# A change to a kernel

A Trainium2 kernel in raw Bass. Each change is traced through the code before it is run; then its result is given, and at the end why.

## The inputs

From the reference program:

~~~python
kernel_name = 'mk_prb_d1_jaxref_r4_178fbd'
_drawn_inputs = setup_inputs
def setup_inputs(seed: int=0):
    np.random.seed(seed)
    _w = jnp.asarray
    def _L0_attn_setup():
        import jax, jax.numpy as jnp
        import numpy as np
        B, T, DM = (4, 512, 256)
        H, DK, DV = (16, 64, 64)
        key = jax.random.key(seed)
        ks = jax.random.split(key, 6)
        s = 0.02
        x = jax.random.normal(ks[0], (B, T, DM), dtype=jnp.float32)
        Wq = jax.random.normal(ks[1], (H, DM, DK), dtype=jnp.float32) * s
        Wk = jax.random.normal(ks[2], (H, DM, DK), dtype=jnp.float32) * s
        Wv = jax.random.normal(ks[3], (H, DM, DV), dtype=jnp.float32) * s
        Wo = jax.random.normal(ks[4], (H * DV, DM), dtype=jnp.float32) * s
        bo = jnp.zeros((DM,), dtype=jnp.float32)
        return {'x': x, 'Wq': Wq, 'Wk': Wk, 'Wv': Wv, 'Wo': Wo, 'bo': bo}
    _L0_attn_in = _L0_attn_setup()
    def _L0_ffn_setup():
        import jax, jax.numpy as jnp
        import numpy as np
        B, S, D = (2, 512, 256)
        I = 128
        E = 16
        TOP_K = 2
        def _mlp(x, wg, wu, wd):
            return jnp.einsum('bsi,id->bsd', jax.nn.silu(x @ wg) * (x @ wu), wd)
        key = jax.random.key(seed)
        ks = jax.random.split(key, 10)
        sc_d = 1.0 / np.sqrt(D)
        sc_i = 1.0 / np.sqrt(I)
        return {'x': jax.random.normal(ks[0], (B, S, D), dtype=jnp.float32), 'gate_w': jax.random.normal(ks[1], (D, E), dtype=jnp.float32) * sc_d, 'gate_b': jnp.zeros((E,), dtype=jnp.float32), 'shared_wg': jax.random.normal(ks[2], (D, I), dtype=jnp.float32) * sc_d, 'shared_wu': jax.random.normal(ks[3], (D, I), dtype=jnp.float32) * sc_d, 'shared_wd': jax.random.normal(ks[4], (I, D), dtype=jnp.float32) * sc_i, 'experts_wg': jax.random.normal(ks[5], (E, D, I), dtype=jnp.float32) * sc_d, 'experts_wu': jax.random.normal(ks[6], (E, D, I), dtype=jnp.float32) * sc_d, 'experts_wd': jax.random.normal(ks[7], (E, I, D), dtype=jnp.float32) * sc_i}
    _L0_ffn_in = _L0_ffn_setup()
    _d = {'L0_attn_x': _L0_attn_in['x'], 'L0_attn_Wq': _L0_attn_in['Wq'], 'L0_attn_Wk': _L0_attn_in['Wk'], 'L0_attn_Wv': _L0_attn_in['Wv'], 'L0_attn_Wo': _L0_attn_in['Wo'], 'L0_attn_bo': _L0_attn_in['bo'], 'L0_ffn_gate_w': _L0_ffn_in['gate_w'], 'L0_ffn_gate_b': _L0_ffn_in['gate_b'], 'L0_ffn_shared_wg': _L0_ffn_in['shared_wg'], 'L0_ffn_shared_wu': _L0_ffn_in['shared_wu'], 'L0_ffn_shared_wd': _L0_ffn_in['shared_wd'], 'L0_ffn_experts_wg': _L0_ffn_in['experts_wg'], 'L0_ffn_experts_wu': _L0_ffn_in['experts_wu'], 'L0_ffn_experts_wd': _L0_ffn_in['experts_wd']}
    _x0 = _d['L0_attn_x']
    _d['L0_attn_x'] = jax.random.normal(jax.random.fold_in(jax.random.key(seed), 1), (16, 512, 256), dtype=_x0.dtype)
    del _x0
    return _d
def setup_inputs(seed=0):
    import zlib
    import numpy as np
    out = dict(_drawn_inputs(seed))
    spreads = {'L0_attn_bo': (0.0, 0.379), 'L0_ffn_gate_b': (0.0, 0.1)}
    factors = {'L0_attn_Wq': 8.0, 'L0_attn_Wk': 8.0, 'L0_attn_Wv': 5.061, 'L0_attn_Wo': 5.084}
    for name, (base, spread) in spreads.items():
        noise = np.random.default_rng([zlib.crc32(name.encode()), seed]).standard_normal(out[name].shape)
        drawn = base * np.exp(spread * noise) if base else spread * noise
        out[name] = jnp.asarray(drawn.astype(out[name].dtype))
    for name, factor in factors.items():
        out[name] = (out[name] * factor).astype(out[name].dtype)
    return out
~~~

## The kernel

This version passes the check below. Parts that the changes do not touch are left out, as marked.

~~~python
from contextlib import ExitStack
import numpy as np
import concourse.bass as bass
from concourse import mybir
F32 = mybir.dt.float32
F32R = mybir.dt.float32r
BF16 = mybir.dt.bfloat16
I32 = mybir.dt.int32
ALU = mybir.AluOpType
ACT = mybir.ActivationFunctionType
AX = mybir.AxisListType
P = 128
B, T, D = 16, 512, 256
H, DK = 16, 64
E, FF = 16, 128
KD = D // P
QT = T // P
NTOK = B * T
TT = NTOK // P
PAIRS = H // 2
HALVES = 2
HI, LO = 0, 1
SCALE = DK ** -0.5
EPS = 1e-5
MASKED = 1e30
# ... lines 26 to 29 left out
WPART = KD * FF
# ... lines 31 to 38 left out
DOWN_COLS = slice(2 * WPART, 3 * WPART)
# ... lines 40 to 43 left out
def stage_a(nc, ins, dram, keep):
    begun = keep["begun"]
    with ExitStack() as ctx:
        def sb(name, shape, dt=F32):
            return ctx.enter_context(nc.sbuf_tensor("a_" + name, shape, dt))
        def pb(name, shape, dt=F32):
# ... lines 50 to 52 left out
        ident = keep["ident"]
# ... lines 54 to 78 left out
        before = sb("before", [P, P], BF16)
# ... lines 80 to 90 left out
        row = sb("row", [P, 1])
# ... lines 92 to 134 left out
        def stage_view(n):
            return staged[:, n * H * DK:(n + 1) * H * DK].rearrange("p (h d) -> p h d", h=H)
        loads = []
        for src, which in ((wq_src, 0), (wk_src, 1)):
# ... lines 139 to 144 left out
        loads.append((wo_src, staged[:, 6 * H * DK:6 * H * DK + PAIRS * D].rearrange("p (j n) -> p j n", j=PAIRS),
                      [wo[:, hl, :, :] for hl in range(2)]))
        with nc.Block() as block:
            @block.sync
            def _(sp):
# ... lines 150 to 168 left out
                for src, view, _ in loads:
                    sp.dma_start(view, src).then_inc(stage_loaded, DMA)
                for n, name in enumerate(("wg", "wu", "wd")):
                    src = ins["L0_ffn_shared_" + name]
                    to = shared_in[:, n * WPART:(n + 1) * WPART]
                    if n < 2:
                        to, src = to.rearrange("p (k f) -> p k f", k=KD), src.rearrange("(k p) f -> p k f", p=P)
                    sp.dma_start(to, src).then_inc(stage_loaded, DMA)
# ... lines 177 to 185 left out
            def _(pool):
# ... lines 187 to 195 left out
                pool.memset(ident[:, :], 0.0).then_inc(made, 1)
                pool.memset(keep["mask"][:, :], 0.0).then_inc(made, 1)
                pool.wait_ge(made, 7)
                pool.affine_select(out=before[:, :], in_=before[:, :], compare_op=ALU.is_gt, fill=0.0, base=0,
                                   pattern=[[1, P]], channel_multiplier=-1).then_inc(made, 1)
                pool.affine_select(out=ident[:, :], in_=ident[:, :], compare_op=ALU.not_equal, fill=1.0, base=0,
                                   pattern=[[-1, P]], channel_multiplier=1).then_inc(made, 1)
                pool.affine_select(out=keep["mask"][:, T - P:T], in_=keep["mask"][:, T - P:T], compare_op=ALU.is_ge,
                                   fill=MASKED, base=0, pattern=[[-1, P]], channel_multiplier=1).then_inc(made, 1)
# ... lines 205 to 207 left out
                for n, (_, view, parts) in enumerate(loads):
# ... lines 209 to 215 left out
            def _(act):
# ... lines 217 to 223 left out
                act.activation(keep["ident_r"][:, :], ident[:, :], ACT.Copy)
                act.activation(gate_w_split[:, HI, :, :], gate_w[:, :, :], ACT.Copy).then_inc(gw_hi, 1)
# ... lines 226 to 228 left out
                def split_xt(b, g, r):
                    act.wait_ge(xnt_stored[r], START + g * DMA)
                    for k in range(KD):
                        act.wait_ge(xt_ready, START + b * KD + k + 1)
                        act.activation(xnt[r][:, HI, k, :], xt_ps[r][:, k, :], ACT.Copy).then_inc(hi_done, 1)
# ... lines 234 to 254 left out
                queries = staged[:, 0:KD * H * DK]
                act.activation(queries, queries, ACT.Copy, scale=-SCALE).then_inc(scaled, 1)
                act.wait_ge(scaled, 1)
                for _, view, parts in loads:
                    src = view if len(parts[HI].shape) == 3 else view.rearrange("p (j h) d -> p j h d", h=2)
                    act.activation(parts[HI], src, ACT.Copy).then_inc(stage_hi, 1)
                act.activation(shared[:, HI, :], shared_in[:, :], ACT.Copy).then_inc(shared_hi, 1)
                act.wait_ge(zero_stored, ZERO_PARTS * DMA)
            @block.vector
            def _(dve):
# ... lines 265 to 267 left out
                def moments(b, loads, r):
                    dve.wait_ge(x_loaded[r], loads * DMA)
                    for q in range(QT):
                        last = dve.bn_stats(stats[r][:, q, :], x_in[r][:, q, :])
                    last.then_inc(step, 1)
                    wait_apart(dve, step, b + 1, begun)
                    for q in range(QT):
                        last = dve.bn_aggr(mean_var[r][:, q, :], stats[r][:, q, :])
                    last.then_inc(mean_done, 1)
                def normalise(b, loads, r, free):
# ... lines 278 to 283 left out
                    for q in range(QT):
                        last = dve.tensor_scalar(xn[r][:, q, :], x_in[r][:, q, :], mean_var[r][:, q, 0:1],
                                                 rstd[r][:, q:q + 1], ALU.subtract, ALU.mult)
                    last.then_inc(xn_done, 1)
# ... lines 288 to 338 left out
                half = TT // 2
                for n in range(2):
                    then(dve.tensor_copy(tile_sum[:, n * half:(n + 1) * half, :],
# ... lines 342 to 354 left out
                for n in range(2):
                    part = spots[:, n * half:(n + 1) * half, :]
# ... lines 357 to 368 left out
            def _(pe):
                pe.wait_ge(made, MADE)
                pe.wait_ge(gw_split, 1)
                with pe.Fori(0, B // 2) as g:
                    for r in range(2):
# ... lines 374 to 376 left out
                        for k in range(KD):
                            for q in range(QT):
                                last = pe.transpose(xt_ps[r][:, k, q * P:(q + 1) * P], xn[r][:, q, k * P:(k + 1) * P],
                                                    ident[:, :])
                            last.then_inc(xt_ready, 1)
# ... lines 382 to 384 left out
                        for k in range(KD):
                            for wa, xb in PASSES:
                                n += 1
                                last = pe.matmul(lg_ps[r][:, :], gate_w_split[:, wa, k, :], xnt[r][:, xb, k, :],
                                                 start=(n == 1), stop=(n == KD * len(PASSES)))
                        last.then_inc(lg_ready, 1)
                        wait_apart(pe, lt_out, START + g * 2, begun)
                        wait_apart(pe, lg_out, START + b + 1, begun)
                        for q in range(QT):
                            last = pe.transpose(lt_ps[r][:, q, 0:E], logits_t[r][:, q * P:(q + 1) * P], ident[0:E, 0:E])
                        last.then_inc(lt_ready, 1)
                pe.wait_ge(both_ready, 1)
                flat = both[:, :, :].rearrange("p t e -> p (t e)")
                for n in range(2):
                    pe.matmul(xt_ps[0][:, n, :], before[:, :], flat[:, n * T:(n + 1) * T], start=True, stop=True)
                    last = pe.matmul(xt_ps[1][:, n, :], ones_b[:, :], flat[:, n * T:(n + 1) * T], start=True, stop=True)
                last.then_inc(rank_ready, 1)
MADE = 13
def stage_b(nc, ins, dram, keep):
    begun = keep["begun"]
    with ExitStack() as ctx:
        def sb(name, shape, dt=F32):
            return ctx.enter_context(nc.sbuf_tensor("b_" + name, shape, dt))
        def pb(name, shape, dt=F32):
# ... lines 409 to 412 left out
        ident, w = keep["ident"], keep["shared"]
# ... lines 414 to 446 left out
        def round_of(g, r, ahead):
            return g + (r + ahead) // DEEP
        with nc.Block() as block:
            @block.sync
            def _(sp):
# ... lines 452 to 457 left out
                def pack(expert):
                    for n, name in enumerate(("wg", "wu", "wd")):
                        to = dram["experts"][bass.ds(expert, 2), :, n * WPART:(n + 1) * WPART]
                        src = ins["L0_ffn_experts_" + name][bass.ds(expert, 2), :, :]
                        for k in range(KD if n < 2 else 1):
                            part = (to[:, :, k * FF:(k + 1) * FF], src[:, k * P:(k + 1) * P, :]) if n < 2 else (to, src)
# ... lines 464 to 488 left out
            def _(pool):
# ... lines 490 to 505 left out
            def _(pe):
                def transposes(b, g, r):
                    pe.wait_ge(rows_loaded[r], (g + 1) * DMA)
                    pe.wait_ge(xt_done, START + b * KD)
                    for k in range(KD):
                        for q in range(QT):
                            last = pe.transpose(xt_ps[:, k, q * P:(q + 1) * P], rows[r][:, q, k * P:(k + 1) * P],
                                                ident[:, :])
                        last.then_inc(xt_ready, 1)
                def step(b, g, r, there):
                    pe.wait_ge(xt_done, START + (b + 1) * KD)
                    pe.wait_ge(hidden_done, START + b)
                    for to, cols in ((gate_ps[r % 2], gate_cols), (up_ps[r % 2], up_cols)):
                        n = 0
                        for k in range(KD):
                            for wa, xb in PASSES:
                                n += 1
                                last = pe.matmul(to[:, :], w[:, wa, cols(k)], xt[r % 2][:, xb, k, :], start=(n == 1),
                                                 stop=(n == KD * len(PASSES)))
                    last.then_inc(gu_ready, 1)
# ... lines 526 to 529 left out
                    for q in range(QT):
                        for n, (ha, wb) in enumerate(PASSES):
                            last = pe.matmul(y_ps[:, q, :], hs[r % 2][:, ha, q * P:(q + 1) * P], w[:, wb, DOWN_COLS],
                                             start=(n == 0), stop=(n == len(PASSES) - 1))
                    last.then_inc(y_ready, 1)
# ... lines 535 to 537 left out
            def _(act):
                def split_xt(b, r):
                    for k in range(KD):
                        act.wait_ge(xt_ready, b * KD + k + 1)
                        act.activation(xt[r % 2][:, HI, k, :], xt_ps[:, k, :], ACT.Copy).then_inc(xt_hi, 1)
                def step(b, g, r, there):
# ... lines 544 to 549 left out
                    act.activation(hs[r % 2][:, HI, :], hidden[r % 2][:, :], ACT.Copy).then_inc(hs_hi, 1)
# ... lines 551 to 553 left out
            def _(dve):
# ... lines 555 to 593 left out
def stage_c(nc, dram, keep):
    begun = keep["begun"]
    with ExitStack() as ctx:
        def sb(name, shape, dt=F32):
            return ctx.enter_context(nc.sbuf_tensor("c_" + name, shape, dt))
        def pb(name, shape, dt=F32):
# ... lines 600 to 604 left out
        ident = keep["ident_r"]
        row = [sb(f"row{r}", [P, 1], I32) for r in range(DEEP)]
# ... lines 607 to 636 left out
        def round_of(g, r, ahead):
            return g + (r + ahead) // DEEP
        with nc.Block() as block:
            @block.sync
            def _(sp):
# ... lines 642 to 659 left out
            def _(pool):
# ... lines 661 to 690 left out
            def _(pe):
                def tick(t, g, r, there):
                    if there(2):
# ... lines 694 to 697 left out
                        for k in range(KD):
                            for s in range(SUB):
                                last = pe.transpose(xt_ps[r % 2][:, k, s * P:(s + 1) * P].bitcast(F32R), x[h][:, s, k * P:(k + 1) * P],
                                                    ident[:, :])
                        last.then_inc(xt_ready, 1)
                    if there(1):
# ... lines 704 to 708 left out
                        for part, cols in enumerate((gate_cols, up_cols)):
                            n = 0
                            for k in range(KD):
                                for wa, xb in PASSES:
                                    n += 1
                                    last = pe.matmul(gu_ps[o][:, part, :], w[h][:, wa, cols(k)], xt[o][:, xb, k, :],
                                                     start=(n == 1), stop=(n == KD * len(PASSES)))
                        last.then_inc(gu_ready, 1)
                    if there(0):
# ... lines 718 to 720 left out
                        for s in range(SUB):
                            for n, (ha, wb) in enumerate(PASSES):
                                last = pe.matmul(y_ps[r % 2][:, s, :], hs[r % 2][:, ha, s * P:(s + 1) * P],
                                                 w[r][:, wb, DOWN_COLS], start=(n == 0), stop=(n == len(PASSES) - 1))
                        last.then_inc(y_ready, 1)
# ... lines 726 to 728 left out
            def _(act):
                def split_weights(g, r):
                    act.wait_ge(w_loaded[r], (g + 1) * DMA)
                    act.activation(w[r][:, HI, :], w_in[r][:, :], ACT.Copy).then_inc(w_hi, 1)
                def take_y(t, g, r):
                    act.wait_ge(y_ready, START + t + 1)
                    act.wait_ge(y_stored[r], START + g * DMA)
                    act.activation(y[r][:, :, :], y_ps[r % 2][:, :, :], ACT.Copy).then_inc(y_done, 1)
                def tick(t, g, r, there):
                    if there(2):
# ... lines 739 to 741 left out
                        act.activation(xt[r % 2][:, HI, :, :], xt_ps[r % 2][:, :, :], ACT.Copy).then_inc(xt_hi, 1)
# ... lines 743 to 751 left out
                    if there(1):
# ... lines 753 to 755 left out
                        act.activation(hs[o][:, HI, :], hidden[o][:, :], ACT.Copy).then_inc(hs_hi, 1)
# ... lines 757 to 760 left out
            def _(dve):
                def look_up(t, r):
                    dve.tensor_copy(row[r][:, :], keep["weight_row"][:, bass.ds(t, 1)]).then_inc(row_done, 1)
                def tick(t, g, r, there):
                    if there(0) and there(FETCH):
                        dve.wait_ge(w_loaded[(r + 2) % DEEP], (round_of(g, r, 2) + 1) * DMA)
                        look_up(t + FETCH, (r + FETCH) % DEEP)
                    if there(2):
                        dve.wait_ge(xt_hi, t + 3)
                        dve.tensor_tensor(xt[r % 2][:, LO, :, :], xt_ps[r % 2][:, :, :],
                                          xt[r % 2][:, HI, :, :].bitcast(F32), ALU.subtract).then_inc(xt_done, 1)
                    if there(1):
                        o = (r + 1) % 2
                        dve.wait_ge(tanh_done, t + 2)
                        dve.scalar_tensor_tensor(gated[o][:, :], tanh[o][:, :], 1.0, gu_ps[o][:, 0, :], ALU.add, ALU.mult
                                                 ).then_inc(gated_done, 1)
                        dve.wait_ge(gated_done, t + 2)
                        dve.scalar_tensor_tensor(hidden[o][:, :], gated[o][:, :], 0.5, gu_ps[o][:, 1, :], ALU.mult,
                                                 ALU.mult).then_inc(hidden_done, 1)
                    if there(0) and there(3):
                        split_down(t + 3, (r + 3) % DEEP)
                    if there(1):
                        dve.wait_ge(hs_hi, t + 2)
                        dve.tensor_tensor(hs[o][:, LO, :], hidden[o][:, :], hs[o][:, HI, :].bitcast(F32),
                                          ALU.subtract).then_inc(hs_done, 1)
                def split_down(t, r):
                    dve.wait_ge(w_hi, t + 1)
                    dve.tensor_tensor(w[r][:, LO, DOWN_COLS], w_in[r][:, DOWN_COLS], w[r][:, HI, DOWN_COLS].bitcast(F32),
                                      ALU.subtract).then_inc(down_split, 1)
                for t in range(FETCH):
                    if t >= DEEP:
                        dve.wait_ge(w_loaded[t % DEEP], DMA)
                    look_up(t, t % DEEP)
                for t in range(3):
                    split_down(t, t)
                ticks(dve, 2, tick)
def stage_d(nc, dram, keep, out):
    begun = keep["begun"]
    with ExitStack() as ctx:
        def sb(name, shape, dt=F32):
            return ctx.enter_context(nc.sbuf_tensor("d_" + name, shape, dt))
        def sem(name):
            return ctx.enter_context(nc.semaphore("d_" + name))
        ident, mask = keep["ident_r"], keep["mask"]
        wqk, wv, wo = keep["wqk"], keep["wv"], keep["wo"]
        xnt = [sb(f"xnt{r}", [P, HALVES, KD, T], F32R) for r in range(2)]
        ks = [[sb(f"ks{r}{hl}", [P, T], F32R) for hl in range(HALVES)] for r in range(2)]
        qs = [[sb(f"qs{r}{hl}", [P, T], F32R) for hl in range(HALVES)] for r in range(2)]
        v = [sb(f"v{r}", [P, QT, 2 * P]) for r in range(2)]
        probs_at = nc.sbuf_base
        probs = sb("probs", [P, QT, 2, T])
        moved = nc.alloc_sbuf_tensor_at("d_probs_moved", [P, QT, 2, T], F32R, offset=probs_at)
        probs_t = {3: sb("probs_t3", [P, 2, 4, P]), 1: sb("probs_t1", [P, 2, 2, P]), 20: sb("probs_t20", [P, 2, 4, P])}
        out_t = [[sb(f"out_t{r}{hl}", [P, PAIRS // 2, T], F32R) for hl in range(HALVES)] for r in range(2)]
        bias = sb("bias", [P, QT, 2])
        total = {31: sb("total31", [P, 4]), 20: sb("total20", [P, 4])}
        inverse = {31: sb("inverse31", [P, 4]), 20: sb("inverse20", [P, 4])}
        base = [sb(f"base{r}", [P, QT, D]) for r in range(2)]
        half_sum = sb("half_sum", [P, QT, D])
        summed = sb("summed", [P, QT, D])
        routed = sb("routed", [P, 2, QT, D])
        ring = [ctx.enter_context(nc.psum_tensor(f"d_bank{n}", [P, T], F32)) for n in range(8)]
        xnt_loaded = [sem(f"xnt_loaded{r}") for r in range(2)]
        base_loaded = [sem(f"base_loaded{r}") for r in range(2)]
        stored = sem("stored")
        p_ready, p_hi, p_out = sem("p_ready"), sem("p_hi"), sem("p_out")
        v_ready = sem("v_ready")
        v_out = [sem(f"v_out{r}") for r in range(2)]
        s_ready, s_out = sem("s_ready"), sem("s_out")
        exp_done, inverse_done, norm_done = sem("exp_done"), sem("inverse_done"), sem("norm_done")
        t_ready = sem("t_ready")
        t_out = [sem(f"t_out{r}") for r in range(2)]
        w_ready, w_hi, w_out = sem("w_ready"), sem("w_hi"), sem("w_out")
        o_ready, o_out = sem("o_ready"), sem("o_out")
        gathered = [sem(f"gathered{q}") for q in range(QT)]
        weighted, first_added, routed_added = sem("weighted"), sem("first_added"), sem("routed_added")
        out_d = out.rearrange("b (q p) d -> b p q d", p=P)
        UNITS = B * PAIRS
        STEPS = range(-2, UNITS + 4)
        GROUP = PAIRS // 2
# ... lines 841 to 847 stand in the diff
            if kind[0] == "s":
                return 0 <= u + 1 < UNITS
            if kind in "kqv":
                return u + 2 < UNITS
            return 4 <= u if kind == "o" else 0 <= u < UNITS
        def emptied(kind, r, u):
            if kind[0] == "t":
                return t_out[r], 3 * u + FILL[int(kind[1:])] + 1
            if kind[0] == "s":
                last = {"s3": 3, "s1": 1, "s20": 0}[kind]
                return s_out, 8 * (u + 1) + NTH[last, r] + 1
            if kind in "kq":
                return p_out, 2 * (u + 2) + "kq".index(kind) + 1
            if kind == "v":
                return v_out[u % 2], (u + 2) // 2 + 1
            return (o_out, u - 3) if kind == "o" else (w_out, u + 1)
        banks, held = {}, [None] * 8
        for u in STEPS:
            for n, kind in enumerate(ORDER):
                at = ((u + 2) * len(ORDER) + n) % 8
                if there(kind, u):
                    r = n % 2 if kind[0] in "st" else 0
                    banks[kind, r, u] = at, held[at] and emptied(*held[at])
                    held[at] = kind, r, u
        def bank(kind, u, r=0):
            return ring[banks[kind, r, u][0]]
        with nc.Block() as block:
            @block.sync
            def _(sp):
                def load_xnt(b):
                    for k in range(KD):
                        sp.dma_start(xnt[b % 2][:, :, k, :].bitcast(F32), dram["xnt"][b].rearrange(
                            "p (a k t) -> p a k t", a=HALVES, k=KD)[:, :, k, :]).then_inc(xnt_loaded[b % 2], DMA)
                def load_base(b):
                    sp.dma_start(base[b % 2][:, :, :], dram["base"][b]).then_inc(base_loaded[b % 2], DMA)
                for b in range(2):
                    load_xnt(b)
                    load_base(b)
                for b in range(B):
                    if b + 2 < B:
                        sp.wait_ge(p_ready, 2 * PAIRS * (b + 1))
                        sp.wait_ge(v_ready, PAIRS * (b + 1))
                        load_xnt(b + 2)
                        sp.wait_ge(o_out, b * PAIRS + GROUP)
                        load_base(b + 2)
                    sp.wait_ge(o_out, (b + 1) * PAIRS)
                    sp.dma_start(out_d[b], summed[:, :, :]).then_inc(stored, DMA)
                sp.wait_ge(stored, B * DMA)
            @block.tensor
            def _(pe):
                def take(kind, u, r=0):
                    at, free = banks[kind, r, u]
                    if free is not None:
                        pe.wait_ge(*free)
                    return ring[at]
                def project(kind, u):
                    to, n = take(kind, u), u + 2
                    pe.wait_ge(xnt_loaded[n // PAIRS % 2], (n // PAIRS // 2 + 1) * KD * DMA)
                    first = True
                    for k in range(KD):
                        for wa, xb in PASSES:
                            last = pe.matmul(to[:, :], wqk[:, n % PAIRS, "qk".index(kind), wa, k, :],
                                             xnt[n // PAIRS % 2][:, xb, k, :], start=first,
                                             stop=(k == KD - 1 and (wa, xb) == PASSES[-1]))
                            first = False
                    last.then_inc(p_ready, 1)
                def project_v(u):
                    to, n = take("v", u), (u + 2) // 2
                    b, cols = n // 4, slice(n % 4 * 2 * P, (n % 4 + 1) * 2 * P)
                    for t in range(2):
                        tok = u % 2 * 2 + t
                        for k in range(KD):
                            for xa, wb in PASSES:
                                last = pe.matmul(to[:, t * 2 * P:(t + 1) * 2 * P], xnt[b % 2][:, xa, k, tok * P:(tok + 1) * P],
                                                 wv[:, wb, k, cols], start=(k == 0 and (xa, wb) == PASSES[0]),
# ... lines 923 to 938 stand in the diff
                    pe.wait_ge(p_out, 2 * (u + 1) + 2)
                    for i, at in PARTS[fill]:
                        cols = (i + 1) * P
                        for n, (qa, kb) in enumerate(PASSES):
                            for h in range(2):
                                last = pe.matmul(to[h][:, at * P:at * P + cols], qs[r][qa][half(h), i * P:(i + 1) * P],
                                                 ks[r][kb][half(h), 0:cols], start=(n == 0), stop=(n == len(PASSES) - 1))
                    last.then_inc(s_ready, 1)
                def weigh(u):
                    to = take("w", u)
                    for r in range(2):
                        pe.wait_ge(t_out[r], 3 * u + 3)
                        pe.wait_ge(v_out[r], u // 2 + 1)
                    for fill, parts in PARTS.items():
                        for i, at in parts:
                            for j in range(i + 1):
                                for h in range(2):
                                    col = u % 2 * P + h * DK
                                    last = pe.matmul(to[half(h), i * P:(i + 1) * P], v[u // 2 % 2][:, j, col:col + DK],
                                                     probs_t[fill][:, h, at + j, :], start=(j == 0), stop=(j == i))
                    last.then_inc(w_ready, 1)
                def project_out(u):
                    to, g, q = take("o", u), (u - 4) // GROUP, (u - 4) % GROUP
                    pe.wait_ge(w_out, (g + 1) * GROUP)
                    for j in range(GROUP):
                        for n, (oa, wb) in enumerate(PASSES):
                            last = pe.matmul(to[:, 0:D], out_t[g % 2][oa][:, j, q * P:(q + 1) * P],
                                             wo[:, wb, g % 2 * GROUP + j, :], start=(j == 0 and n == 0),
                                             stop=(j == GROUP - 1 and n == len(PASSES) - 1))
                    last.then_inc(o_ready, 1)
                for u in STEPS:
                    attends = 0 <= u < UNITS
# ... lines 971 to 990 stand in the diff
            def _(act):
# ... lines 992 to 999 stand in the diff
                    part = probs[:, i, h, 0:(i + 1) * P]
                    act.activation(part, part, ACT.Exp, bias=bias[:, i, h:h + 1], scale=-1.0,
                                   accum_out=total[which][:, at % 4:at % 4 + 1]).then_inc(exp_done, 1)
                def split_projected(kind, u):
                    n = 2 * (u + 2) + "kq".index(kind)
                    act.wait_ge(p_ready, n + 1)
                    act.activation((ks if kind == "k" else qs)[u % 2][HI][:, :], bank(kind, u)[:, :], ACT.Copy
                                   ).then_inc(p_hi, 1)
                def take_v(u):
                    n = (u + 2) // 2
                    act.wait_ge(v_ready, 2 * n + 1)
                    act.activation(v[n % 2][:, 0:2, :].rearrange("p q n -> p (q n)"), bank("v", u)[:, :], ACT.Copy
                                   ).then_inc(v_out[0], 1)
                def split_out(u):
                    g = u // GROUP
                    act.wait_ge(w_ready, u + 1)
                    act.activation(out_t[g % 2][HI][:, u % GROUP, :], bank("w", u)[:, :], ACT.Copy).then_inc(w_hi, 1)
                for u in STEPS:
                    attends, ahead = 0 <= u < UNITS, there("s3", u)
                    if 0 <= u - 1 < UNITS:
                        split_out(u - 1)
# ... lines 1021 to 1044 stand in the diff
            def _(dve):
# ... lines 1046 to 1053 stand in the diff
                    dve.wait_ge(s_ready, 3 * (u + 1) + FILL[fill] + 1)
                    dve.tensor_tensor_reduce(out=probs[:, i, h, 0:cols], in0=bank(f"s{fill}", u, h)[:, at * P:at * P + cols],
                                             in1=mask[:, T - cols:T], scale=1.0, scalar=3e38, op0=ALU.add, op1=ALU.min,
                                             accum_out=bias[:, i, h:h + 1]).then_inc(s_out, 1)
                def invert(which, n):
                    dve.wait_ge(exp_done, 8 * n + (4 if which == 31 else 8))
                    dve.reciprocal(inverse[which][:, :], total[which][:, :]).then_inc(inverse_done, 1)
                def split_projected(kind, u):
                    n, to = 2 * (u + 2) + "kq".index(kind), (ks if kind == "k" else qs)[u % 2]
                    dve.wait_ge(p_hi, n + 1)
                    dve.tensor_tensor(to[LO][:, :], bank(kind, u)[:, :], to[HI][:, :].bitcast(F32), ALU.subtract
                                      ).then_inc(p_out, 1)
                def take_v(u):
                    n = (u + 2) // 2
                    dve.wait_ge(v_ready, 2 * n + 2)
                    dve.tensor_copy(v[n % 2][:, 2:4, :].rearrange("p q n -> p (q n)"), bank("v", u)[:, :]).then_inc(v_out[1], 1)
                def split_out(u):
                    to, j = out_t[u // GROUP % 2], u % GROUP
                    dve.wait_ge(w_hi, u + 1)
                    dve.tensor_tensor(to[LO][:, j, :], bank("w", u)[:, :], to[HI][:, j, :].bitcast(F32), ALU.subtract
                                      ).then_inc(w_out, 1)
                def add_out(u):
                    g, q = (u - 4) // GROUP, (u - 4) % GROUP
                    b = g // 2
                    if g % 2 == 0:
                        to, other = half_sum, base[b % 2]
                        dve.wait_ge(routed_added, b * QT + q + 1)
                    else:
                        to, other = summed, half_sum
                        if b:
                            dve.wait_ge(stored, b * DMA)
                        dve.wait_ge(o_out, u - 4)
                    dve.wait_ge(o_ready, u - 3)
                    dve.tensor_tensor(to[:, q, :], bank("o", u)[:, 0:D], other[:, q, :], ALU.add).then_inc(o_out, 1)
                for u in STEPS:
                    attends, ahead = 0 <= u < UNITS, there("s3", u)
                    if 0 <= u - 1 < UNITS:
                        split_out(u - 1)
# ... lines 1092 to 1120 stand in the diff
                def gather(b, q):
                    if b:
                        pool.wait_ge(routed_added, (b - 1) * QT + q + 1)
                    for n in range(2):
                        col = b * QT + q
                        pool.indirect_dma_start(
                            out=routed[:, n, q, :], out_offset=None, in_=dram["routed"][:, :],
                            in_offset=bass.IndirectOffsetOnAxis(ap=keep["slot"][n][:, col:col + 1], axis=0),
                            bounds_check=SLOTS - 1, oob_is_err=False).then_inc(gathered[q], DMA)
                def add_routed(b, q):
                    nth, col = b * QT + q, b * QT + q
                    pool.wait_ge(gathered[q], (b + 1) * 2 * DMA)
                    for n in range(2):
                        pool.tensor_scalar(routed[:, n, q, :], routed[:, n, q, :], keep["weight"][n][:, col:col + 1], 1.0,
                                           ALU.mult, ALU.mult).then_inc(weighted, 1)
                    pool.wait_ge(base_loaded[b % 2], (b // 2 + 1) * DMA)
                    pool.wait_ge(weighted, (nth + 1) * 2)
                    pool.tensor_tensor(base[b % 2][:, q, :], base[b % 2][:, q, :], routed[:, 0, q, :], ALU.add
                                       ).then_inc(first_added, 1)
                    pool.wait_ge(first_added, nth + 1)
                    pool.tensor_tensor(base[b % 2][:, q, :], base[b % 2][:, q, :], routed[:, 1, q, :], ALU.add
                                       ).then_inc(routed_added, 1)
                def normalise(i, h, n):
                    at, which = NTH[i, h], 31 if i in (3, 1) else 20
                    pool.wait_ge(inverse_done, 2 * n + 1 + at // 4)
                    part = probs[:, i, h, 0:(i + 1) * P]
                    pool.tensor_scalar(part, part, inverse[which][:, at % 4:at % 4 + 1], 1.0, ALU.mult, ALU.mult
                                       ).then_inc(norm_done, 1)
                for q in range(QT):
                    gather(0, q)
                for u in STEPS:
                    b, k = u // PAIRS, u % PAIRS
                    if there("s3", u):
                        for i in (3, 1):
                            for h in range(2):
                                normalise(i, h, u + 1)
                    if 0 <= u < UNITS:
                        if k < QT:
                            add_routed(b, k)
                        elif b + 1 < B:
                            gather(b + 1, k - QT)
                    if there("s20", u):
                        for i in (2, 0):
                            for h in range(2):
                                normalise(i, h, u + 1)
                for q in range(QT):
                    pool.wait_ge(gathered[q], B * 2 * DMA)
def program(nc, ins, out):
    with ExitStack() as ctx:
        def sb(name, shape, dt=F32):
            return ctx.enter_context(nc.sbuf_tensor(name, shape, dt))
        dram = {
            "xn": nc.dram_tensor("xn_rows", [B, P, QT, D], F32).ap(),
            "xnt": nc.dram_tensor("xnt_split", [B, P, HALVES * KD * T], F32).ap(),
            "base": nc.dram_tensor("base_rows", [B, P, QT, D], F32).ap(),
            "experts": nc.dram_tensor("expert_rows", [E, P, WROW], F32).ap(),
            "queued": nc.dram_tensor("queued_rows", [SLOTS, D], F32).ap(),
            "routed": nc.dram_tensor("routed_rows", [SLOTS, D], F32).ap(),
        }
        keep = {
            "begun": ctx.enter_context(nc.semaphore("begun")),
            "ident": sb("ident", [P, P]),
            "ident_r": sb("ident_r", [P, P], F32R),
            "mask": sb("mask", [P, T]),
            "wqk": sb("wqk_all", [P, PAIRS, 2, HALVES, KD, P], F32R),
            "wv": sb("wv_all", [P, HALVES, KD, H * DK], F32R),
            "wo": sb("wo_all", [P, HALVES, PAIRS, D], F32R),
            "shared": sb("shared_all", [P, HALVES, WROW], F32R),
            "weight": [sb(f"weight{n}", [P, TT]) for n in range(2)],
            "slot": [sb(f"slot{n}", [P, TT], I32) for n in range(2)],
            "weight_row": sb("weight_row", [P, SLOT_TILES], I32),
        }
        stage_a(nc, ins, dram, keep)
        stage_b(nc, ins, dram, keep)
        stage_c(nc, dram, keep)
        stage_d(nc, dram, keep, out)
NAMES = ["L0_attn_x", "L0_attn_Wq", "L0_attn_Wk", "L0_attn_Wv", "L0_attn_Wo", "L0_attn_bo", "L0_ffn_gate_w",
         "L0_ffn_gate_b", "L0_ffn_shared_wg", "L0_ffn_shared_wu", "L0_ffn_shared_wd", "L0_ffn_experts_wg",
# ... lines 1199 to 1212 left out
~~~

## The check

Each version is built for the chip and then run in the instruction-level simulator with its race detector on. The run must end, and the outputs must be finite and agree with the reference within bounds. A version can fail by a data race, a semaphore race, a deadlock, NaN or inf, wrong values, a read of memory that it has not written, or a refusal by the build. The simulator fills memory that was never written with NaN and refuses most reads of bytes that still belong to an earlier tile. The race detector takes semaphore waits and drains, with what follows from them, as order. Queue order serves between TensorE's matmuls and transposes, except in the row-tile case below; on another engine it does not order a compute instruction's write after an earlier compute instruction's read, whatever the distance. It also counts as data races, when nothing orders them, two engines on one PSUM bank and 32-partition quadrant, reads included; two matmuls from different row tiles of one tiling mode into one bank and quadrant; and two Pool instructions in which different Q7 cores both read or both write the same 16 partitions, the cores being counted from each operand's start partition. A wait on an engine's compute instruction covers its earlier compute instructions. Most reads of SBUF or PSUM bytes last written under another tensor's name are refused, padding included.

## Change 1, to the kernel above

~~~diff
--- before.py
+++ after.py
@@ -841,7 +841,7 @@
         NTH = {(3, 0): 0, (3, 1): 1, (1, 0): 2, (1, 1): 3, (2, 0): 4, (2, 1): 5, (0, 0): 6, (0, 1): 7}
         FILL = {3: 0, 1: 1, 20: 2}
         PARTS = {3: ((3, 0),), 1: ((1, 0),), 20: ((2, 0), (0, 3))}
-        ORDER = ("t3", "t3", "t1", "t1", "s3", "s3", "s1", "s1", "k", "v", "t20", "t20", "s20", "s20", "q", "o", "w")
+        ORDER = ("t3", "t3", "t1", "t1", "k", "v", "s3", "s3", "s1", "s1", "t20", "t20", "q", "o", "s20", "s20", "w")
         def half(r):
             return slice(r * DK, (r + 1) * DK)
         def there(kind, u):
@@ -923,16 +923,13 @@
                                                  stop=(k == KD - 1 and (xa, wb) == PASSES[-1]))
                     last.then_inc(v_ready, 1)
                 def transposes(fill, u):
-                    to = [take(f"t{fill}", u, r) for r in range(2)]
+                    to = [take(f"t{fill}", u, h) for h in range(2)]
                     pe.wait_ge(norm_done, 8 * u + NTH[PARTS[fill][-1][0], 1] + 1)
-                    slots = sum(i + 1 for i, _ in PARTS[fill])
                     for i, at in PARTS[fill]:
-                        for h in range(2):
-                            for j in range(i + 1):
-                                for r in range(2):
-                                    off = (h * slots + at + j) * DK
-                                    last = pe.transpose(to[r][:, off:off + DK].bitcast(F32R),
-                                                        moved[half(r), i, h, j * P:(j + 1) * P], ident[half(r), half(r)])
+                        for j in range(i + 1):
+                            for h in range(2):
+                                last = pe.transpose(to[h][:, (at + j) * P:(at + j + 1) * P].bitcast(F32R),
+                                                    moved[:, i, h, j * P:(j + 1) * P], ident[:, :])
                     last.then_inc(t_ready, 1)
                 def scores(fill, u):
                     to, r = [take(f"s{fill}", u, h) for h in range(2)], (u + 1) % 2
@@ -971,20 +968,20 @@
                     if attends:
                         transposes(3, u)
                         transposes(1, u)
+                    if there("k", u):
+                        project("k", u)
+                        project_v(u)
                     if there("s3", u):
                         scores(3, u)
                         scores(1, u)
-                    if there("k", u):
-                        project("k", u)
-                        project_v(u)
                     if attends:
                         transposes(20, u)
-                    if there("s20", u):
-                        scores(20, u)
                     if there("q", u):
                         project("q", u)
                     if there("o", u):
                         project_out(u)
+                    if there("s20", u):
+                        scores(20, u)
                     if attends:
                         weigh(u)
             @block.scalar
@@ -992,8 +989,8 @@
                 def take_probs(fill, u):
                     act.wait_ge(t_ready, 3 * u + FILL[fill] + 1)
                     slots = probs_t[fill].shape[2]
-                    act.activation(probs_t[fill][:, :, :, half(0)], bank(f"t{fill}", u)[:, 0:2 * slots * DK].rearrange(
-                        "p (h j n) -> p h j n", h=2, n=DK), ACT.Copy).then_inc(t_out[0], 1)
+                    act.activation(probs_t[fill][:, 0, :, :].rearrange("p j n -> p (j n)"),
+                                   bank(f"t{fill}", u)[:, 0:slots * P], ACT.Copy).then_inc(t_out[0], 1)
                 def exponential(i, h, n):
                     at, which = NTH[i, h], 31 if i in (3, 1) else 20
                     act.wait_ge(s_out, 8 * n + at + 1)
@@ -1021,24 +1018,22 @@
                     if attends:
                         take_probs(3, u)
                         take_probs(1, u)
+                    if there("k", u):
+                        split_projected("k", u)
+                    if there("v", u) and u % 2 == 0:
+                        take_v(u)
                     if ahead:
                         exponential(3, 0, u + 1)
-                    if there("k", u):
-                        split_projected("k", u)
-                    if ahead:
                         exponential(3, 1, u + 1)
                         exponential(1, 0, u + 1)
                         exponential(1, 1, u + 1)
-                    if there("v", u) and u % 2 == 0:
-                        take_v(u)
                     if attends:
                         take_probs(20, u)
+                    if there("q", u):
+                        split_projected("q", u)
                     if ahead:
                         exponential(2, 0, u + 1)
                         exponential(2, 1, u + 1)
-                    if there("q", u):
-                        split_projected("q", u)
-                    if ahead:
                         exponential(0, 0, u + 1)
                         exponential(0, 1, u + 1)
             @block.vector
@@ -1046,8 +1041,8 @@
                 def take_probs(fill, u):
                     dve.wait_ge(t_ready, 3 * u + FILL[fill] + 1)
                     slots = probs_t[fill].shape[2]
-                    dve.tensor_copy(probs_t[fill][:, :, :, half(1)], bank(f"t{fill}", u, 1)[:, 0:2 * slots * DK].rearrange(
-                        "p (h j n) -> p h j n", h=2, n=DK)).then_inc(t_out[1], 1)
+                    dve.tensor_copy(probs_t[fill][:, 1, :, :].rearrange("p j n -> p (j n)"),
+                                    bank(f"t{fill}", u, 1)[:, 0:slots * P]).then_inc(t_out[1], 1)
                 def maximum(i, h, u):
                     fill = 20 if i in (2, 0) else i
                     at, cols = dict(PARTS[fill])[i], (i + 1) * P
@@ -1092,29 +1087,28 @@
                     if attends:
                         take_probs(3, u)
                         take_probs(1, u)
+                    if there("k", u):
+                        split_projected("k", u)
+                    if there("v", u) and u % 2:
+                        take_v(u)
                     if ahead:
                         maximum(3, 0, u)
                         maximum(3, 1, u)
                         maximum(1, 0, u)
-                    if there("k", u):
-                        split_projected("k", u)
-                    if ahead:
                         maximum(1, 1, u)
-                    if there("v", u) and u % 2:
-                        take_v(u)
                     if attends:
                         take_probs(20, u)
                     if ahead:
                         invert(31, u + 1)
-                        maximum(2, 0, u)
-                        maximum(2, 1, u)
-                        maximum(0, 0, u)
-                        maximum(0, 1, u)
                     if there("q", u):
                         split_projected("q", u)
                     if there("o", u):
                         add_out(u)
                     if ahead:
+                        maximum(2, 0, u)
+                        maximum(2, 1, u)
+                        maximum(0, 0, u)
+                        maximum(0, 1, u)
                         invert(20, u + 1)
             @block.gpsimd
             def _(pool):
~~~

### Trace

1. Hunks in order.
- `ORDER`: k and v move ahead of s3/s1; q and o ahead of s20. This changes bank numbers and bank-release waits.
- `transposes`: four 64-wide row-tile pieces become one 128x128 transpose per (j, h), into bank h; it uses `moved`, all of `ident`, and `t_ready`.
- PE step loop: project k/v before scores 3/1; q and project_out before scores 20.
- ACT `take_probs`: writes `probs_t[fill][:, 0]` from bank 0. ACT loop: k split and take_v before the exponentials, q split before exp 2.
- DVE `take_probs`: writes `probs_t[fill][:, 1]` from bank 1. DVE loop: k split and take_v ahead of all maxima; maxima of 2 and 0 after q split and add_out.

2. Does `r = n % 2` still number the pairs properly? New positions: t3 0,1; t1 2,3; k 4; v 5; s3 6,7; s1 8,9; t20 10,11; q 12; o 13; s20 14,15; w 16. Each pair begins on an even n, so r is 0 then 1. The length stays 17, and the PE loop issues in exactly this order, so holder bookkeeping matches issue.

3. Transposed layout. Input `moved[:, i, h, j*P:(j+1)*P]` is [128 queries, 128 keys]; output is [keys, queries] at columns `(at + j) * P`. `weigh` reads `probs_t[fill][:, h, at + j, :]` with keys on partitions, so h is the bank and at+j the slot. Fill 3: slots 0..3, 512 columns, one bank. Fill 1: slots 0,1. Fill 20: i=2 fills 0..2, i=0 fills slot 3. The takes read `0:slots * P` = 512, 256, 512 columns, all written, so nothing stale is read.

4. Legality. Output bitcast to F32R, F32R input, `ident_r` full [128,128]: stage_c's transpose has the same form with `ident[:, :]`. All of `ident_r` is written by `act.activation(keep["ident_r"][:, :], ident[:, :], ACT.Copy)`. The `moved` blocks with j <= i lie within the columns 0:(i+1)*P that `normalise` wrote on all partitions; the alias name is the one already used for the read. Both copies are 2-D [128, slots*128] F32 from PSUM to contiguous SBUF. The 128-row transposes no longer use different row tiles, and h=0 and h=1 land in separate banks.

5. Holder of each bank eight positions back, middle step u:
- t3 <- s1b(u-1), t20a(u-1); t1 <- t20b(u-1), q(u-1)
- k <- o(u-1); v <- s20a(u-1)
- s3 <- s20b(u-1), w(u-1); s1 <- t3a, t3b(u)
- t20 <- t1a, t1b(u); q <- k(u); o <- v(u)
- s20 <- s3a, s3b(u); w <- s1a(u).
Every holder is earlier in PE order. The remaining question is whether the draining engine gets there without later PE work.

6. Cycle test in step u. DVE runs split_out(u-1), takes 3/1, k split, odd take_v, maxima 3/1, take 20, invert31, q split, add_out, maxima 2/0, invert20.
- s3b needs `w_out` u: DVE's first act in the step, after w(u-1). Closed.
- q needs `p_out` 2(u+2)+1: the k split precedes any maximum, and its ACT half precedes any exponential. Closed.
- o needs `v_out`: take_v comes before the maxima or exponentials on both engines.
- `project_out` needs `w_out` (g+1)*4; at u=4 that is 4, given by split_out(3) in DVE step 4.
- s20a needs s_out 8(u+1)+1 from maximum(3,0), which waits only on s3.
- DVE add_out stands before maxima 2/0, and PE issues o before s20; the orders agree.
- invert31 waits exp_done 8(u+1)+4; ACT reaches those four before take 20, using s_out values DVE already gave.

7. Pool side: t3(u) waits norm_done 8u+2, t20(u) 8u+8, both from Pool step u-1. Those need invert20 at the end of DVE step u-1, whose maxima follow s20(u-1). add_out at u=4 needs routed_added 1, from Pool step 0; at u=12 it needs 5, from step 8. Neither depends on a later PE instruction.

8. Ends. At u=-2 only k, v, q run: banks 4, 5, and 4 again after p_out 1. At u=-1 scores begin, needing p_out 2, given in step -2. At u=127 s, k, v and q are absent; w's bank goes back to t3a(127), t_out 382, drained in that step. At u=128 o needs w_out 128, from split_out(127) at that DVE step's start. No stall.

9. Counts behind `emptied`. s_out still goes up in NTH order 3,3,1,1,2,2,0,0; p_out as k then q; t_out as t3, t1, t20; v_out[0] only on ACT, v_out[1] only on DVE. Each semaphore has one incrementing engine in the same order, so no count can be met by the wrong instruction.

10. Reuse of `probs`. maximum(3) for u+1 overwrites what t3(u) read. It waits for s3's `s_ready`, and scores 3 stands after t3 and t1 on PE. Maxima 2/0 wait for s20, after t20(u). The Trainium skill's TensorE page says matmuls start and complete in program order, so the semaphore covers them. Pool's earlier write is ordered through norm_done.

11. Does the earlier k projection overwrite live operands? The k split of step u writes ks[u%2]; scores at step u read index (u+1)%2. The last reader of ks[u%2] is s20(u-1), ahead of k(u) on PE and so covered by p_ready. qs[u%2] has the same last reader; s20(u), now behind q, reads the other index.

12. Reuse of v, probs_t and small buffers. v: even u writes slot (u/2+1)%2, last read by weigh(u-1), before v(u). probs_t3: weigh(u-1) precedes t3(u), covered by t_ready; `weigh` waits on both `t_out[r]` at 3u+3, so either engine's half has landed. `total31` is rewritten by exp after s_out 8(u+1)+1, a later DVE increment than invert31(u); `total20` waits 8(u+1)+5, past invert20(u). `inverse` rewrites pass through s_ready, hence through the norm_done that t3/t1/t20 awaited. `bias` follows the same chain back to exp_done.

13. add_out order: half_sum's rewrite in an even group follows w_out (g+1)*4, given in DVE step 4g+4 after the previous odd group's reads; o_ready carries it. PSUM sharing: the ACT and DVE takes use different banks, and k, q, w readers pass through p_hi and w_hi before the second engine reads.

14. Weighing: no fault is met. The riskiest new access is the full-width transpose with its per-head banks; it is closed by `weigh`'s index `[:, h, at + j, :]` and the double `t_out` wait. The reordered bank ring is the next risk, closed by the agreeing engine orders of step 6. The forecast is a pass.

Verdict before the run: it passes the check (chance of passing: 91 in 100).

### Result

The version passed the check. It also gave the right result on a Trainium2 chip.

## Why change 1 passed

A near version failed with a data race:

~~~text
RaceCondition: Single-core race (core 0)
WRITE(d_probs) without proper synchronization with prior op READ(d_probs_moved_3009) which is PE instruction #2649, but this WRITE is only synchronized with PE instructions through #2642.
Prior Instruction I-3242 :  PE Matmult wait:S[d_norm_done]>=2 out=[dt.float32r@d_bank6_set:[[512, 128], [1, 128]]] in=[dt.float32r@ident_r_set:[[128, 128], [1, 128]], dt.float32r@d_probs_moved_3009_set+3072:[[4096, 128], [1, 128]]] start_tensor_calc=True stop_tensor_calc=True is_transpose=True tile_size=(128, 128) tile_position=(0, 0) 
[cut]
~~~

From that version to this one (the hunks that bear on the fault; 4 others are left out):

~~~diff
--- before.py
+++ after.py
@@ -966,7 +966,4 @@
                 for u in STEPS:
                     attends = 0 <= u < UNITS
-                    if there("s3", u):
-                        scores(3, u)
-                        scores(1, u)
                     if attends:
                         transposes(3, u)
@@ -975,6 +972,7 @@
                         project("k", u)
                         project_v(u)
-                    if there("s20", u):
-                        scores(20, u)
+                    if there("s3", u):
+                        scores(3, u)
+                        scores(1, u)
                     if attends:
                         transposes(20, u)
@@ -983,4 +981,6 @@
                     if there("o", u):
                         project_out(u)
+                    if there("s20", u):
+                        scores(20, u)
                     if attends:
                         weigh(u)
@@ -1087,27 +1085,20 @@
                     if 0 <= u - 1 < UNITS:
                         split_out(u - 1)
+                    if attends:
+                        take_probs(3, u)
+                        take_probs(1, u)
+                    if there("k", u):
+                        split_projected("k", u)
+                    if there("v", u) and u % 2:
+                        take_v(u)
                     if ahead:
                         maximum(3, 0, u)
                         maximum(3, 1, u)
-                    if attends:
-                        take_probs(3, u)
-                        take_probs(1, u)
-                    if ahead:
                         maximum(1, 0, u)
-                    if there("k", u):
-                        split_projected("k", u)
-                    if ahead:
                         maximum(1, 1, u)
-                    if there("v", u) and u % 2:
-                        take_v(u)
-                    if ahead:
-                        invert(31, u + 1)
-                        maximum(2, 0, u)
-                        maximum(2, 1, u)
                     if attends:
                         take_probs(20, u)
                     if ahead:
-                        maximum(0, 0, u)
-                        maximum(0, 1, u)
+                        invert(31, u + 1)
                     if there("q", u):
                         split_projected("q", u)
@@ -1115,4 +1106,8 @@
                         add_out(u)
                     if ahead:
+                        maximum(2, 0, u)
+                        maximum(2, 1, u)
+                        maximum(0, 0, u)
+                        maximum(0, 1, u)
                         invert(20, u + 1)
             @block.gpsimd
~~~

The riskiest point is reuse of `probs`. In step u, `transposes(3, u)` reads `moved`, an alias of the same bytes, and `maximum(3, h, u)` then writes the next unit's scores there. Two lines order this. On PE, `scores(3, u)` stands after `transposes(3, u)`, so `dve.wait_ge(s_ready, 3 * (u + 1) + FILL[fill] + 1)` covers the reads. On DVE, `take_probs(3, u)` precedes the maxima and waits on `t_ready`.

The near version broke both: scores 3 and 1 came before the transposes, and `maximum(3, 0, u)` came before `take_probs(3, u)`. Its message shows a read of `d_probs_moved_3009_set+3072` with `S[d_norm_done]>=2`. 3072 is 3·1024, so i=3, h=0, j=0, at u=0. The write was synchronized only through PE #2642, seven short of #2649. The writer is not named; it is likely `maximum(3, 0, 0)`, whose wait ended at s3. Scores 20 against `maximum(2, h, u)` had the same shape there (not run to a report). The deciding rule is in the check and the message: another engine's compute write needs a wait or a drain, with what follows from them, that covers the earlier read. The TensorE page's program-order completion lets one PE increment cover earlier transposes.

The trace in hindsight. Step 10 decided it: it named the overwrite of what `t3(u)` read and the `s_ready` wait that follows the transposes on PE, exactly the order whose absence raced in the near version. It did not mention the second guard, the DVE `take_probs` wait on `t_ready` ahead of the maxima. Two statements of the trace are false, though neither touches the verdict. Step 1 counts four 64-wide pieces for each (j, h); the removed loop made two, one for each `half(r)`. Step 7 says that both norm_done waits need invert20; that holds for the 8u+8 of t20(u), while the 8u+2 of t3(u) needs only invert31, since `normalise` of i=3 waits for inverse_done 2n+1. The holder table, the u=127 value 382 and the end value 128 recount correctly. The result settles the deadlock doubts of steps 6 to 8 and the full-width transpose of steps 3 and 4, on the chip as well. No verdict rested on a left-out line.

To carry over. When scores, transposes and their consumers are reordered around an in-place buffer read through an alias, check that the semaphore the overwriting instruction waits on is incremented after the last read of the old contents, not merely after the new data is ready.
